# A change to a kernel

A Trainium2 kernel in Tile for eight cores. Each change is traced through the code before it is run; then its result is given, and at the end why.

## The inputs

From the reference program:

~~~python
kernel_name = 'mk_flamingo_gated_d2_seqx_r4_683667'
~~~

The reference program's inputs, by name, type and shape, before any split over the cores:

~~~text
x: bfloat16 [8, 256, 256]
ctx_1024: bfloat16 [8, 256, 256]
g_xattn: bfloat16 [2]
g_ffn: bfloat16 [2]
L0_ffn_gate_w: bfloat16 [32, 256]
L0_ffn_gate_bias: bfloat16 [32]
L0_ffn_w_gate: bfloat16 [32, 128, 256]
L0_ffn_w_up: bfloat16 [32, 128, 256]
L0_ffn_w_down: bfloat16 [32, 256, 128]
L0_ffn_sh_gate: bfloat16 [256, 256]
L0_ffn_sh_up: bfloat16 [256, 256]
L0_ffn_sh_down: bfloat16 [256, 256]
L1_xattn_Wq: bfloat16 [256, 256]
L1_xattn_bq: bfloat16 [256]
L1_xattn_Wk: bfloat16 [256, 256]
L1_xattn_bk: bfloat16 [256]
L1_xattn_Wv: bfloat16 [256, 256]
L1_xattn_bv: bfloat16 [256]
L1_xattn_Wo: bfloat16 [256, 256]
L1_xattn_bo: bfloat16 [256]
L1_ffn_gate_w: bfloat16 [2, 256]
L1_ffn_w1: bfloat16 [2, 256, 1024]
L1_ffn_b1: bfloat16 [2, 1024]
L1_ffn_w2: bfloat16 [2, 1024, 256]
L1_ffn_b2: bfloat16 [2, 256]
L1_ffn_sw1: bfloat16 [256, 1024]
L1_ffn_sb1: bfloat16 [1024]
L1_ffn_sw2: bfloat16 [1024, 256]
L1_ffn_sb2: bfloat16 [256]
~~~

## The kernel

This version passes the check below. Parts that the changes do not touch are left out, as marked.

~~~python
import numpy as np
import ml_dtypes
from concourse import mybir, bass
BF = mybir.dt.bfloat16
F32 = mybir.dt.float32
ACTF = mybir.ActivationFunctionType
ALU = mybir.AluOpType
AX = mybir.AxisListType
NEG = -1.0e30
I32 = mybir.dt.int32
RSQ_MAGIC = float(0x5F3759DF - (1 << 22))
GROUPS = [list(range(8))]
# ... lines 13 to 21 left out
def _constants():
    i = np.arange(128)
    ident = np.eye(128)
# ... lines 25 to 28 left out
    t0h, t1h = b(t0), b(t1)
    t0l, t1l = b(t0 - t0h.astype(np.float64)), b(t1 - t1h.astype(np.float64))
# ... lines 31 to 43 left out
def kernel(tc, ins, outs):
    ET = mybir.EngineType
    with tc.manual_schedule(engines={ET.PE, ET.Activation, ET.DVE, ET.SP}):
        _body(tc, ins, outs)
def _body(tc, ins, outs):
    nc = tc.nc
    V, S, P, T, D = nc.vector, nc.scalar, nc.gpsimd, nc.tensor, nc.sync
    out = outs[0]
    cst_np, offs = _constants()
    cst_d = nc.inline_tensor(cst_np, name="cst")
    with (
        tc.sbuf_pool(name="keep", bufs=1) as kp,
# ... lines 56 to 63 stand in the diff
        def abank(dt=F32, name="a"):
            return pa.tile([128, 512 if dt == F32 else 1024], dt, name=name, tag="a")
        def obank(dt=F32, name="o"):
            return po.tile([128, 512 if dt == F32 else 1024], dt, name=name, tag="o")
        def K(shape, dt, name):
            return kp.tile(shape, dt, name=name)
        def cp(eng, o, i):
            if eng is S:
                S.copy(o, i)
            else:
                eng.tensor_copy(o, i)
        def mm(o, l, r, start, stop):
            T.matmul(o, l, r, start=start, stop=stop, skip_group_check=True)
        x_sb = K([128, 2, 256], BF, "x_sb")
        c_sb = K([128, 2, 256], BF, "c_sb")
# ... lines 79 to 86 stand in the diff
        gts = K([128, 4], F32, "gts")
        graw = K([128, 4], BF, "graw")
        P.dma_start(out=graw[:, 0:2], in_=ins["g_xattn"][:].partition_broadcast(128))
        P.dma_start(out=graw[:, 2:4], in_=ins["g_ffn"][:].partition_broadcast(128))
        gbias = K([128, 32], BF, "gbias")
        P.dma_start(out=gbias[:], in_=ins["L0_ffn_gate_bias"][:].partition_broadcast(128))
        D.dma_start(out=gw[:], in_=ins["L0_ffn_gate_w"][:, :])
        weg = K([128, 4, 256], BF, "weg")
        weu = K([128, 4, 256], BF, "weu")
        wed = K([128, 4, 256], BF, "wed")
        D.dma_start(out=weg[:], in_=ins["L0_ffn_w_gate"].rearrange("e i h -> i e h"))
        D.dma_start(out=weu[:], in_=ins["L0_ffn_w_up"].rearrange("e i h -> i e h"))
        D.dma_start(out=wed[:], in_=ins["L0_ffn_w_down"].rearrange("e (p a) i -> p e (a i)", a=2))
        shg = K([128, 2, 256], BF, "shg")
        shu = K([128, 2, 256], BF, "shu")
        shd = K([128, 2, 256], BF, "shd")
        wk = K([128, 2, 256], BF, "wk")
        wv = K([128, 2, 256], BF, "wv")
        wq = K([128, 2, 256], BF, "wq")
        wo = K([128, 2, 256], BF, "wo")
# ... lines 107 to 109 left out
        brow = K([8, 4, 32], BF, "brow")
        P.memset(brow[:].rearrange("r j d -> r (j d)"), 0.0)
        D.dma_start(out=brow[0:4, :, 0:16], in_=ins["L1_xattn_bq"].rearrange("(s j d) -> s j d", s=4, j=4))
        D.dma_start(out=brow[4:8, :, 0:16], in_=ins["L1_xattn_bk"].rearrange("(s j d) -> s j d", s=4, j=4))
        bvo = K([1, 2, 256], BF, "bvo")
        D.dma_start(out=bvo[0:1, 0, :], in_=ins["L1_xattn_bv"][:].unsqueeze(0))
        D.dma_start(out=bvo[0:1, 1, :], in_=ins["L1_xattn_bo"][:].unsqueeze(0))
        D.dma_start(out=cst[:, nT:], in_=cst_d[:, nT:])
        gw1b = K([128, 2, 256], BF, "gw1b")
        D.dma_start(out=gw1b[:].rearrange("p a f -> p (a f)"), in_=ins["L1_ffn_gate_w"].rearrange("a f -> (a f)").partition_broadcast(128))
        ones = K([128, 512], BF, "ones")
        V.memset(ones[:], 1.0)
        identf = K([128, 128], F32, "identf")
        wkT = K([128, 2, 4, 4, 32], BF, "wkT")
        wqT = K([128, 2, 4, 4, 32], BF, "wqT")
        vv = K([128, 2, 16, 17], BF, "vv")
        mpad = K([128, 2, 4, 128], BF, "mpad")
        P.tensor_copy(identf[:], ident)
        P.memset(wkT[:].rearrange("p c s j d -> p (c s j d)"), 0.0)
        P.memset(wqT[:].rearrange("p c s j d -> p (c s j d)"), 0.0)
        P.memset(vv[:].rearrange("p a h d -> p (a h d)"), 1.0)
        P.memset(mpad[:].rearrange("p a s c -> p (a s c)"), 0.0)
        w1 = K([128, 3, 2, 1024], BF, "w1")
# ... lines 133 to 176 stand in the diff
        csq = K([128, 2, 256], F32, "csq")
        chi = K([128, 2, 256], BF, "chi")
# ... lines 179 to 214 stand in the diff
            T.transpose(ps[:, c * 32:(c + 1) * 32], gw[:, c * 128:(c + 1) * 128], ident[:32, :32])
        S.copy(gwT[:].rearrange("p c e -> p (c e)"), ps[:, 0:64])
        shgT = K([128, 2, 256], BF, "shgT")
        shuT = K([128, 2, 256], BF, "shuT")
        shdT = K([128, 2, 256], BF, "shdT")
        wvT = K([128, 2, 256], BF, "wvT")
        woT = K([128, 2, 256], BF, "woT")
        wegT = K([128, 4, 2, 128], BF, "wegT")
        weuT = K([128, 4, 2, 128], BF, "weuT")
        wedT = K([128, 4, 256], BF, "wedT")
        def e_t(src, dst, e2, eng, bk):
# ... lines 226 to 230 left out
        def d_t(e2, eng, bk):
            ps = bk(BF, name="wtp")
            for ee in range(2):
                for a in range(2):
                    T.transpose(ps[:, (ee * 2 + a) * 128:(ee * 2 + a + 1) * 128], wed[:, e2 * 2 + ee, a * 128:(a + 1) * 128], ident)
            for ee in range(2):
                cp(eng, wedT[:, e2 * 2 + ee, :].rearrange("i (p a) -> i a p", a=2), ps[:, ee * 256:(ee + 1) * 256].rearrange("i (a p) -> i a p", a=2))
        def sq_t(src, dst, eng, bk):
            ps = bk(BF, name="wtp")
            for c in range(2):
                for o in range(2):
                    T.transpose(ps[:, c * 256 + o * 128:c * 256 + (o + 1) * 128], src[:, o, c * 128:(c + 1) * 128], ident)
            cp(eng, dst[:].rearrange("p c o -> p (c o)"), ps[:, 0:512])
        def sq_tp(src, dst, scale, bk):
            ps = bk(BF, name="wtp")
            for c in range(2):
                for o in range(2):
                    T.transpose(ps[:, c * 256 + o * 128:c * 256 + (o + 1) * 128], src[:, o, c * 128:(c + 1) * 128], ident)
            for c in range(2):
                S.activation(dst[:, c, :, :, 0:16], ps[:, c * 256:(c + 1) * 256].rearrange("p (s j d) -> p s j d", s=4, j=4), ACTF.Copy, scale=scale)
        e_t(weg, wegT, 0, S, gbank)
        e_t(weg, wegT, 1, S, gbank)
        e_t(weu, weuT, 0, S, gbank)
        e_t(weu, weuT, 1, S, gbank)
        def h_t(tt):
            tps = abank(name="tps")
            for c in range(2):
# ... lines 258 to 265 stand in the diff
            incs = [cc.remote_dma_broadcast_einops(
                every[:, tt].rearrange("p r c t -> p r (c t)"), hhi[:, tt].rearrange("p c t -> p (c t)"),
                remote_sem=cc.sems[tt], repeat="R p f -> S p R f") for tt in range(2)]
            for tt in range(2):
                cc.wait_inc(cc.sems[tt], incs[tt], acquire=[every[:, tt]])
        lg = obank(name="lg")
        n = 0
        for tt in range(2):
            for c in range(2):
                for hh in (hhi, hlo):
                    mm(lg[:, tt * 32:(tt + 1) * 32], hh[:, tt, c, :], gwT[:, c, :], n == 0, n == 7)
# ... lines 277 to 321 stand in the diff
        cb = K([128, 2, 4, 8, 128], BF, "cb")
        def comb_exchange():
            for tt in range(2):
                T.transpose(cps[0:32, tt * 128:(tt + 1) * 128], comb[:, tt, :], identf[:])
            S.copy(combT[:].rearrange("e a t -> e (a t)"), cps[0:32, 0:256])
            with tc.collective(replica_groups=GROUPS, shared_outs=[call[:, :, :, :]], sems=1) as cc:
                inc = 0
                for tt in range(2):
                    inc += cc.remote_dma_broadcast_einops(
                        call[tt], combT[:, tt, :], remote_sem=cc.sems[0], rearrange="R (S e) t -> S e R t")
                cc.wait_inc(cc.sems[0], inc, acquire=[call[:, :, :, :]])
            for tt in range(2):
# ... lines 334 to 373 stand in the diff
        obs = {}
        def gu(tt, u):
            q, e = u // 4, u % 4
            GU = gbank(name="GU")
            hr = every[:, tt, 2 * q:2 * q + 2]
            for half, w_ in ((0, wegT), (1, weuT)):
# ... lines 380 to 386 stand in the diff
        a2s = {}
        def scale(tt, u):
            q, e = u // 4, u % 4
            a2 = mp.tile([128, 256], BF, name="a2")
            V.tensor_tensor(a2[:], a1s[tt, u][:], cb[:, tt, e, 2 * q:2 * q + 2, :].rearrange("p r t -> p (r t)"), ALU.mult)
            a2s[tt, u] = a2
        def down(tt, u, ev):
            q, e = u // 4, u % 4
            if e == 0:
                obs[tt, q] = obank()
            ob, a2 = obs[tt, q], a2s[tt, u]
            for r in range(2):
                mm(ob[:, r * 256:(r + 1) * 256], a2[:, r * 128:(r + 1) * 128], wedT[:, e, :], e == 0 and r == 0, e == 3 and r == 1)
            if e == 3:
                cp(ev(q), send[:, tt, 2 * q:2 * q + 2, :].rearrange("p r f -> p (r f)"), ob[:])
        def exchange(tt):
            with tc.collective(replica_groups=GROUPS, shared_outs=[part[:, tt]], sems=1) as cc:
                inc = cc.remote_dma_broadcast_einops(part[:, tt], send[:, tt], remote_sem=cc.sems[0], rearrange="R p S f -> S p R f")
# ... lines 405 to 524 stand in the diff
            mm(fo[:, 0:256], ones[0:3, 0:128], b2r[:], True, False)
            order = (4, 5, 0, 1, 2, 3)
            hds = []
            def f2(i):
                for k in range(4):
                    mm(fo[:, 0:256], hds[i][:, k, :], w2[:, order[i] * 4 + k, :], False, i == 5 and k == 3)
            for i, g in enumerate(order):
                ps = gbank(name="hid")
                hd = wp.tile([128, 4, 128], BF, name="hd", tag="hd", bufs=6)
                hds.append(hd)
                for k in range(4):
                    kk = g * 4 + k
                    e, col = kk // 8, (kk % 8) * 128
                    for c in range(2):
                        mm(ps[:, k * 128:(k + 1) * 128], w1[:, e, c, col:col + 128], yT[:, e, c, :], k == 0 and c == 0, k == 3 and c == 1)
                for k in range(4):
                    kk = g * 4 + k
                    if engs[k] == "S":
                        S.activation(hd[:, k, :], ps[:, k * 128:(k + 1) * 128], ACTF.Relu, bias=b1c[:, kk:kk + 1])
                    else:
# ... lines 545 to 551 stand in the diff
            with tc.collective(replica_groups=GROUPS, shared_outs=[oall[:, tt]], sems=1) as cc:
# ... lines 553 to 633 stand in the diff
~~~

## The check

Each version is built for the chip and then run in the instruction-level simulator with its race detector on. The run must end, and the outputs must be finite and agree with the reference within bounds. A version can fail by a data race, a semaphore race, a deadlock, NaN or inf, wrong values, a read of memory that it has not written, or a refusal by the build. The simulator fills memory that was never written with NaN and refuses most reads of bytes that still belong to an earlier tile. Tile gives a tile its slot at its first write; tiles of one tag take their slots in the order in which the code first writes them, while other ready work may be reordered; a deadlock over slots is found when the kernel is built.

## Change 1, to the kernel above

~~~diff
--- before.py
+++ after.py
@@ -56,8 +56,8 @@
         tc.sbuf_pool(name="work", bufs=2) as wp,
         tc.sbuf_pool(name="moe", bufs=6) as mp,
         tc.psum_pool(name="psg", bufs=3) as pg,
-        tc.psum_pool(name="psa", bufs=3) as pa,
-        tc.psum_pool(name="pso", bufs=2) as po,
+        tc.psum_pool(name="psa", bufs=4) as pa,
+        tc.psum_pool(name="pso", bufs=1) as po,
     ):
         def gbank(dt=F32, name="g"):
             return pg.tile([128, 512 if dt == F32 else 1024], dt, name=name, tag="g")
@@ -79,8 +79,8 @@
         cst = K([128, cst_np.shape[1]], BF, "cst_sb")
         gw = K([32, 256], BF, "gw")
         nT = offs[4][1]
+        D.dma_start(out=x_sb[:], in_=ins["x"][0].rearrange("(a p) f -> p a f", p=128))
         D.dma_start(out=c_sb[:], in_=ins["ctx_1024"][0].rearrange("(a p) f -> p a f", p=128))
-        D.dma_start(out=x_sb[:], in_=ins["x"][0].rearrange("(a p) f -> p a f", p=128))
         D.dma_start(out=cst[:, 0:nT], in_=cst_d[:, 0:nT])
         C = [cst[:, a:b] for a, b in offs]
         t0h, t0l, t1h, t1l, ident, mS0, mS1, mT, mB = C
@@ -133,44 +133,45 @@
         w2 = K([128, 24, 256], BF, "w2")
         b1r = K([24, 128], BF, "b1r")
         b2r = K([3, 256], BF, "b2r")
-        def load_ffn(gate):
-            P.tensor_copy(b1r[0:1, 0:1], gate)
-            P.tensor_copy(b2r[0:1, 0:1], gate)
-            for e in range(3):
+        def load_ffn(gate, first):
+            if first:
+                D.dma_start(out=b1r[0:16, :], in_=ins["L1_ffn_b1"].rearrange("e (k p) -> (e k) p", p=128))
+                D.dma_start(out=b1r[16:24, :], in_=ins["L1_ffn_sb1"].rearrange("(k p) -> k p", p=128))
+                D.dma_start(out=b2r[0:2, :], in_=ins["L1_ffn_b2"][:, :])
+                D.dma_start(out=b2r[2:3, :], in_=ins["L1_ffn_sb2"][:].unsqueeze(0))
+            for e in ((2,) if first else (0, 1)):
                 P.tensor_copy(w1[0:1, e, 0, 0:1], gate)
                 P.tensor_copy(w2[0:1, 8 * e, 0:1], gate)
-            D.dma_start(out=b1r[0:16, :], in_=ins["L1_ffn_b1"].rearrange("e (k p) -> (e k) p", p=128))
-            D.dma_start(out=b1r[16:24, :], in_=ins["L1_ffn_sb1"].rearrange("(k p) -> k p", p=128))
-            D.dma_start(out=b2r[0:2, :], in_=ins["L1_ffn_b2"][:, :])
-            D.dma_start(out=b2r[2:3, :], in_=ins["L1_ffn_sb2"][:].unsqueeze(0))
-            for e in range(2):
-                D.dma_start(out=w1[:, e], in_=ins["L1_ffn_w1"][e].rearrange("(c p) h -> p c h", p=128))
-                D.dma_start(out=w2[:, 8 * e:8 * e + 8], in_=ins["L1_ffn_w2"][e].rearrange("(k p) f -> p k f", p=128))
-            D.dma_start(out=w1[:, 2], in_=ins["L1_ffn_sw1"].rearrange("(c p) h -> p c h", p=128))
-            D.dma_start(out=w2[:, 16:24], in_=ins["L1_ffn_sw2"].rearrange("(k p) f -> p k f", p=128))
-        def rsqrt(rs, var, n, name):
-            vh = wp.tile([128, n], F32, name="vh_" + name)
-            na = wp.tile([128, n], F32, name="na_" + name)
-            V.tensor_scalar(vh[:], var, 1e-5, 0.5, ALU.add, ALU.mult)
-            V.tensor_scalar(rs.bitcast(I32), vh[:].bitcast(I32), -0.5, RSQ_MAGIC, ALU.mult, ALU.add)
-            for _ in range(2):
-                V.tensor_tensor(na[:], rs, rs, ALU.mult)
-                V.tensor_tensor(na[:], na[:], vh[:], ALU.mult)
-                V.scalar_tensor_tensor(rs, na[:], 1.5, rs, ALU.subtract, ALU.mult)
-        def stats(src, name):
-            st = wp.tile([128, 6], F32, name="st_" + name)
-            mv = wp.tile([128, 2], F32, name="mv_" + name)
-            rs = wp.tile([128, 1], F32, name="rs_" + name)
-            V.bn_stats(st[:], src)
-            V.bn_aggr(mv[:], st[:])
+                w1d = ins["L1_ffn_sw1"] if e == 2 else ins["L1_ffn_w1"][e]
+                w2d = ins["L1_ffn_sw2"] if e == 2 else ins["L1_ffn_w2"][e]
+                D.dma_start(out=w1[:, e], in_=w1d.rearrange("(c p) h -> p c h", p=128))
+                D.dma_start(out=w2[:, 8 * e:8 * e + 8], in_=w2d.rearrange("(k p) f -> p k f", p=128))
+        def rsqrt(rs, var, name):
             vh = wp.tile([128, 1], F32, name="vh_" + name)
             na = wp.tile([128, 1], F32, name="na_" + name)
-            V.tensor_scalar(vh[:], mv[:, 1:2], 1e-5, 0.5, ALU.add, ALU.mult)
-            V.tensor_scalar(rs[:].bitcast(I32), vh[:].bitcast(I32), -0.5, RSQ_MAGIC, ALU.mult, ALU.add)
+            V.tensor_scalar(vh[:], var, 1e-5, 0.5, ALU.add, ALU.mult)
+            yield
+            V.tensor_scalar(rs.bitcast(I32), vh[:].bitcast(I32), -0.5, RSQ_MAGIC, ALU.mult, ALU.add)
+            yield
             for _ in range(2):
-                V.scalar_tensor_tensor(na[:], rs[:], vh[:], rs[:], ALU.mult, ALU.mult)
-                V.scalar_tensor_tensor(rs[:], na[:], 1.5, rs[:], ALU.subtract, ALU.mult)
-            return mv, rs
+                V.scalar_tensor_tensor(na[:], rs, vh[:], rs, ALU.mult, ALU.mult)
+                yield
+                V.scalar_tensor_tensor(rs, na[:], 1.5, rs, ALU.subtract, ALU.mult)
+                yield
+        def rsqrt_act(rs, var):
+            S.activation(rs, var, ACTF.Ln, bias=eps[:])
+            S.activation(rs, rs, ACTF.Exp, scale=-0.5)
+        def run(g, n=1000):
+            for _ in range(n):
+                if next(g, "end") == "end":
+                    return False
+            return True
+        def robin(*gs):
+            gs = list(gs)
+            while gs:
+                gs = [g for g in gs if run(g, 1)]
+        eps = K([128, 1], F32, "eps")
+        V.memset(eps[:], 1e-5)
         wps = obank(name="warm")
         for _ in range(5):
             mm(wps[:], ones[:, 0:128], ones[:], True, True)
@@ -179,36 +180,56 @@
         clo = K([128, 2, 256], BF, "clo")
         for a in range(2):
             S.activation(csq[:, a, :], c_sb[:, a, :], ACTF.Square)
-        for a in range(2):
-            V.tensor_tensor(chi[:, a, :], c_sb[:, a, :], c_sb[:, a, :], ALU.mult)
-        for a in range(2):
-            V.tensor_tensor(clo[:, a, :], csq[:, a, :], chi[:, a, :], ALU.subtract)
-        Rps = [abank(name="Rps"), gbank(name="Rps")]
-        for n, (m, c_) in enumerate(((t0h, chi), (t0l, chi), (t0h, clo))):
-            mm(Rps[0][:, 0:256], m, c_[:, 0, :], n == 0, n == 2)
-        for n, (m, c_, a) in enumerate(((t1h, chi, 0), (t1l, chi, 0), (t1h, clo, 0), (t0h, chi, 1), (t0l, chi, 1), (t0h, clo, 1))):
-            mm(Rps[1][:, 0:256], m, c_[:, a, :], n == 0, n == 5)
         S.activation(gts[:], graw[:], ACTF.Tanh)
         tgx0, tgx1, tgf0, tgf1 = (gts[:, k:k + 1] for k in range(4))
-        st = K([128, 2, 6], F32, "st_a")
-        mva = K([128, 2, 2], F32, "mv_a")
-        rsa = K([128, 2], F32, "rs_a")
-        for tt in range(2):
-            V.bn_stats(st[:, tt, :], x_sb[:, tt, :])
-        for tt in range(2):
-            V.bn_aggr(mva[:, tt, :], st[:, tt, :])
-        rsqrt(rsa[:], mva[:, :, 1], 2, "a")
-        V.tensor_scalar(rsa[:], rsa[:], tgx0, None, ALU.mult)
         x1 = K([128, 2, 256], F32, "x1")
         hln = K([128, 2, 256], F32, "hln")
         hhi = K([128, 2, 2, 128], BF, "hhi")
         hlo = K([128, 2, 2, 128], BF, "hlo")
-        for tt in range(2):
+        mva = K([128, 2, 2], F32, "mv_a")
+        rsa = K([128, 2], F32, "rs_a")
+        Rps = [abank(name="Rps"), abank(name="Rps")]
+        def xstats(tt):
+            st = wp.tile([128, 6], F32, name="st_a")
+            V.bn_stats(st[:], x_sb[:, tt, :])
+            yield
+            V.bn_aggr(mva[:, tt, :], st[:])
+            yield
+            rs = rsa[:, tt:tt + 1]
+            yield from rsqrt(rs, mva[:, tt, 1:2], "a")
+            V.tensor_tensor(rs, rs, tgx0, ALU.mult)
+            yield
+        def csplit():
+            for a in range(2):
+                yield
+                V.tensor_tensor(chi[:, a, :], c_sb[:, a, :], c_sb[:, a, :], ALU.mult)
+            for a in range(2):
+                yield
+                V.tensor_tensor(clo[:, a, :], csq[:, a, :], chi[:, a, :], ALU.subtract)
+        robin(xstats(0), xstats(1), csplit())
+        for n, (m, c_) in enumerate(((t0h, chi), (t0l, chi), (t0h, clo))):
+            mm(Rps[0][:, 0:256], m, c_[:, 0, :], n == 0, n == 2)
+        for n, (m, c_, a) in enumerate(((t1h, chi, 0), (t1l, chi, 0), (t0h, chi, 1), (t0l, chi, 1), (t1h, clo, 0), (t0h, clo, 1))):
+            mm(Rps[1][:, 0:256], m, c_[:, a, :], n == 0, n == 5)
+        def ln0(tt):
+            if tt:
+                yield
+                yield
             tmp = wp.tile([128, 256], F32, name="tmpA")
             V.scalar_tensor_tensor(tmp[:], x_sb[:, tt, :], mva[:, tt, 0:1], Rps[tt][:, 0:256], ALU.subtract, ALU.mult)
+            yield
             V.scalar_tensor_tensor(x1[:, tt, :], tmp[:], rsa[:, tt:tt + 1], x_sb[:, tt, :], ALU.mult, ALU.add)
-            mv, rs = stats(x1[:, tt, :], "b")
+            yield
+            st = wp.tile([128, 6], F32, name="st_b")
+            mv = wp.tile([128, 2], F32, name="mv_b")
+            rs = wp.tile([128, 1], F32, name="rs_b")
+            V.bn_stats(st[:], x1[:, tt, :])
+            yield
+            V.bn_aggr(mv[:], st[:])
+            yield
+            yield from rsqrt(rs[:], mv[:, 1:2], "b")
             V.tensor_scalar(hln[:, tt, :], x1[:, tt, :], mv[:, 0:1], rs[:], ALU.subtract, ALU.mult)
+        robin(ln0(0), ln0(1))
         gwT = K([128, 2, 32], BF, "gwT")
         ps = obank(BF, name="gwtp")
         for c in range(2):
@@ -258,8 +279,12 @@
                 T.transpose(tps[:, c * 128:(c + 1) * 128], hln[:, tt, c * 128:(c + 1) * 128], identf[:])
             S.copy(hhi[:, tt].rearrange("p c t -> p (c t)"), tps[:, 0:256])
             V.tensor_tensor(hlo[:, tt].rearrange("p c t -> p (c t)"), tps[:, 0:256], hhi[:, tt].rearrange("p c t -> p (c t)"), ALU.subtract)
+        d_t(0, S, gbank)
+        d_t(1, S, gbank)
+        sq_t(shg, shgT, S, gbank)
         h_t(0)
-        d_t(0, S, gbank)
+        sq_t(shu, shuT, S, gbank)
+        sq_t(shd, shdT, S, gbank)
         h_t(1)
         every = K([128, 2, 8, 2, 128], BF, "every")
         with tc.collective(replica_groups=GROUPS, shared_outs=[every[:]], sems=2) as cc:
@@ -277,45 +302,69 @@
                     n += 1
         ex = wp.tile([128, 2, 32], F32, name="ex")
         S.activation(ex[:].rearrange("p a e -> p (a e)"), lg[:, 0:64], ACTF.Exp, scale=-1.0)
-        sc0 = wp.tile([128, 2, 32], F32, name="sc0")
-        V.tensor_scalar(ex[:], ex[:], 1.0, None, ALU.add)
-        V.reciprocal(sc0[:], ex[:])
-        sc = wp.tile([128, 2, 32], F32, name="sc")
-        V.tensor_tensor(sc[:], sc0[:], gbias[:].unsqueeze(1).to_broadcast([128, 2, 32]), ALU.add)
-        s4 = sc[:].rearrange("p a (g k) -> p (a g) k", k=4)
-        mx = wp.tile([128, 16, 2], F32, name="mx")
-        mn = wp.tile([128, 16, 2], F32, name="mn")
-        V.tensor_tensor(mx[:], s4[:, :, 0:2], s4[:, :, 2:4], ALU.max)
-        V.tensor_tensor(mn[:], s4[:, :, 0:2], s4[:, :, 2:4], ALU.min)
-        t1_ = wp.tile([128, 16], F32, name="t1_")
-        t2_ = wp.tile([128, 16], F32, name="t2_")
-        t3_ = wp.tile([128, 16], F32, name="t3_")
-        V.tensor_tensor(t1_[:], mx[:, :, 0], mx[:, :, 1], ALU.max)
-        V.tensor_tensor(t2_[:], mx[:, :, 0], mx[:, :, 1], ALU.min)
-        V.tensor_tensor(t3_[:], mn[:, :, 0], mn[:, :, 1], ALU.max)
-        V.tensor_tensor(t2_[:], t2_[:], t3_[:], ALU.max)
-        gsx = wp.tile([128, 2, 12], F32, name="gsx")
-        V.memset(gsx[:], 1.0e30)
-        V.tensor_tensor(gsx[:, :, 0:8], t1_[:].rearrange("p (a g) -> p a g", a=2), t2_[:].rearrange("p (a g) -> p a g", a=2), ALU.add)
-        comb = wp.tile([128, 2, 32], F32, name="comb")
-        for tt in range(2):
-            v8 = wp.tile([128, 8], F32, name="v8")
-            rep = wp.tile([128, 12], F32, name="rep")
-            V.max(v8[:], gsx[:, tt, :])
-            V.match_replace(rep[:], v8[:], gsx[:, tt, :], NEG)
-            msk = wp.tile([128, 8, 4], F32, name="msk")
-            V.scalar_tensor_tensor(msk[:], rep[:, 0:8].unsqueeze(2).to_broadcast([128, 8, 4]), NEG, sc[:, tt, :].rearrange("p (g k) -> p g k", k=4), ALU.is_equal, ALU.mult)
-            mskf = msk[:].rearrange("p g k -> p (g k)")
-            w8 = wp.tile([128, 8], F32, name="w8")
-            rep2 = wp.tile([128, 32], F32, name="rep2")
-            V.max(w8[:], mskf)
-            V.match_replace(rep2[:], w8[:], mskf, NEG)
-            ssum = wp.tile([128, 1], F32, name="ssum")
-            selw = wp.tile([128, 32], F32, name="selw")
-            V.scalar_tensor_tensor(selw[:], rep2[:], NEG, sc0[:, tt, :], ALU.is_equal, ALU.mult, accum_out=ssum[:])
-            V.tensor_scalar(ssum[:], ssum[:], 1e-20, None, ALU.add)
-            V.reciprocal(ssum[:], ssum[:])
-            V.tensor_scalar(comb[:, tt, :], selw[:], ssum[:], 2.5, ALU.mult, ALU.mult)
+        S.preload_act_table_set("silu_and_others")
+        load_ffn(every[0:1, 1, 7, 1, 0:1], True)
+        comb = K([128, 2, 32], F32, "comb")
+        def router():
+            sc0 = wp.tile([128, 2, 32], F32, name="sc0")
+            V.tensor_scalar(ex[:], ex[:], 1.0, None, ALU.add)
+            yield
+            V.reciprocal(sc0[:], ex[:])
+            yield
+            sc = wp.tile([128, 2, 32], F32, name="sc")
+            V.tensor_tensor(sc[:], sc0[:], gbias[:].unsqueeze(1).to_broadcast([128, 2, 32]), ALU.add)
+            yield
+            s4 = sc[:].rearrange("p a (g k) -> p (a g) k", k=4)
+            mx = wp.tile([128, 16, 2], F32, name="mx")
+            mn = wp.tile([128, 16, 2], F32, name="mn")
+            V.tensor_tensor(mx[:], s4[:, :, 0:2], s4[:, :, 2:4], ALU.max)
+            V.tensor_tensor(mn[:], s4[:, :, 0:2], s4[:, :, 2:4], ALU.min)
+            yield
+            t1_ = wp.tile([128, 16], F32, name="t1_")
+            t2_ = wp.tile([128, 16], F32, name="t2_")
+            t3_ = wp.tile([128, 16], F32, name="t3_")
+            V.tensor_tensor(t1_[:], mx[:, :, 0], mx[:, :, 1], ALU.max)
+            V.tensor_tensor(t2_[:], mx[:, :, 0], mx[:, :, 1], ALU.min)
+            V.tensor_tensor(t3_[:], mn[:, :, 0], mn[:, :, 1], ALU.max)
+            yield
+            V.tensor_tensor(t2_[:], t2_[:], t3_[:], ALU.max)
+            yield
+            gsx = wp.tile([128, 2, 12], F32, name="gsx")
+            V.memset(gsx[:, :, 8:12], 1.0e30)
+            V.tensor_tensor(gsx[:, :, 0:8], t1_[:].rearrange("p (a g) -> p a g", a=2), t2_[:].rearrange("p (a g) -> p a g", a=2), ALU.add)
+            yield
+            def pick(tt):
+                v8 = wp.tile([128, 8], F32, name="v8")
+                rep = wp.tile([128, 12], F32, name="rep")
+                V.max(v8[:], gsx[:, tt, :])
+                yield
+                V.match_replace(rep[:], v8[:], gsx[:, tt, :], NEG)
+                yield
+                msk = wp.tile([128, 8, 4], F32, name="msk")
+                V.scalar_tensor_tensor(msk[:], rep[:, 0:8].unsqueeze(2).to_broadcast([128, 8, 4]), NEG, sc[:, tt, :].rearrange("p (g k) -> p g k", k=4), ALU.is_equal, ALU.mult)
+                yield
+                mskf = msk[:].rearrange("p g k -> p (g k)")
+                w8 = wp.tile([128, 8], F32, name="w8")
+                rep2 = wp.tile([128, 32], F32, name="rep2")
+                V.max(w8[:], mskf)
+                yield
+                V.match_replace(rep2[:], w8[:], mskf, NEG)
+                yield
+                ssum = wp.tile([128, 1], F32, name="ssum")
+                selw = wp.tile([128, 32], F32, name="selw")
+                V.scalar_tensor_tensor(selw[:], rep2[:], NEG, sc0[:, tt, :], ALU.is_equal, ALU.mult, accum_out=ssum[:])
+                yield
+                V.tensor_scalar(ssum[:], ssum[:], 1e-20, None, ALU.add)
+                yield
+                V.reciprocal(ssum[:], ssum[:])
+                yield
+                V.tensor_scalar(comb[:, tt, :], selw[:], ssum[:], 2.5, ALU.mult, ALU.mult)
+            p0, p1 = pick(0), pick(1)
+            more = True
+            while more:
+                more = run(p0, 1)
+                more = run(p1, 1) or more
+                yield
         cps = obank(name="cps")
         combT = K([32, 2, 128], BF, "combT")
         call = nc.dram_tensor("call", [2, 4, 8, 128], BF)
@@ -334,40 +383,60 @@
                 for e in range(0, 4, 2):
                     D.dma_start(out=cb[:, tt, e:e + 2].rearrange("p e r t -> p (e r t)"),
                                 in_=call[tt, e:e + 2].rearrange("e r t -> (e r t)").partition_broadcast(128))
-            load_ffn(cb[0:1, 1, 3, 0, 0:1])
-        d_t(1, S, gbank)
-        sq_t(shg, shgT, S, gbank)
-        sq_t(shu, shuT, S, gbank)
-        sq_t(shd, shdT, S, gbank)
-        gps, ups = abank(name="sgp"), abank(name="sup")
-        for w_, ps in ((shgT, gps), (shuT, ups)):
-            for m in range(2):
-                for c in range(2):
-                    mm(ps[:, m * 256:(m + 1) * 256], w_[:, c, m * 128:(m + 1) * 128], hhi[:, :, c, :], m == 0 and c == 0, m == 1 and c == 1)
+            load_ffn(cb[0:1, 1, 3, 0, 0:1], False)
         ssg = mp.tile([128, 512], BF, name="ssg")
         sact = K([128, 2, 256], BF, "sact")
-        S.activation(ssg[:], gps[:], ACTF.Silu)
-        sq_tp(wk, wkT, 1.0, gbank)
         cT = K([128, 2, 256], BF, "cT")
-        sq_t(c_sb, cT, S, gbank)
-        ps = obank(BF, name="btp")
-        T.transpose(ps[:, 0:8], brow[:].rearrange("r j d -> r (j d)"), ident[:8, :8])
         bqk = K([128, 8], F32, "bqk")
         nrow = K([128, 1], F32, "nrow")
-        V.tensor_reduce(nrow[:], ident.rearrange("p (j d) -> p j d", d=32)[:, :, 16:17], AX.XY, ALU.add, negate=True)
-        V.tensor_copy(bqk[:], ps[:, 0:8])
-        V.tensor_scalar(bqk[:, 0:4], bqk[:, 0:4], 0.25, None, ALU.mult)
-        V.tensor_scalar(bqk[:, 4:8], bqk[:, 4:8], nrow[:], None, ALU.add)
-        V.tensor_tensor(sact[:].rearrange("p m t -> p (m t)"), ssg[:], ups[:], ALU.mult)
         kT = K([128, 4, 256], BF, "kT")
-        for s2 in range(2):
-            ps = abank(name="kps")
+        x1s = K([128, 2, 256], F32, "x1s")
+        def prep():
+            gps, ups = abank(name="sgp"), abank(name="sup")
+            for w_, ps in ((shgT, gps), (shuT, ups)):
+                for m in range(2):
+                    for c in range(2):
+                        mm(ps[:, m * 256:(m + 1) * 256], w_[:, c, m * 128:(m + 1) * 128], hhi[:, :, c, :], m == 0 and c == 0, m == 1 and c == 1)
+            S.activation(ssg[:], gps[:], ACTF.Silu)
+            yield
+            V.tensor_tensor(sact[:].rearrange("p m t -> p (m t)"), ssg[:], ups[:], ALU.mult)
+            sq_tp(wk, wkT, 1.0, abank)
+            yield
+            sq_t(c_sb, cT, S, abank)
+            ps = abank(BF, name="btp")
+            T.transpose(ps[:, 0:8], brow[:].rearrange("r j d -> r (j d)"), ident[:8, :8])
+            V.tensor_reduce(nrow[:], ident.rearrange("p (j d) -> p j d", d=32)[:, :, 16:17], AX.XY, ALU.add, negate=True)
+            V.tensor_copy(bqk[:], ps[:, 0:8])
+            yield
+            sq_t(wv, wvT, S, abank)
+            V.tensor_scalar(bqk[:, 0:4], bqk[:, 0:4], 0.25, None, ALU.mult)
+            V.tensor_scalar(bqk[:, 4:8], bqk[:, 4:8], nrow[:], None, ALU.add)
+            yield
+            for s2 in range(2):
+                ps = abank(name="kps")
+                for s_ in range(2):
+                    for c in range(2):
+                        mm(ps[:, s_ * 256:(s_ + 1) * 256], wkT[:, c, s2 * 2 + s_].rearrange("p j d -> p (j d)"), cT[:, c, :], s_ == 0 and c == 0, s_ == 1 and c == 1)
+                for s_ in range(2):
+                    S.activation(kT[:, s2 * 2 + s_, :], ps[:, s_ * 256:(s_ + 1) * 256], ACTF.Identity, bias=bqk[:, 4 + 2 * s2 + s_:5 + 2 * s2 + s_])
+                yield
+            ps = abank(name="vps")
             for s_ in range(2):
+                mm(ps[:, s_ * 256:(s_ + 1) * 256], ones[0:1, 0:128], bvo[0:1, 0, :], s_ == 0, False)
                 for c in range(2):
-                    mm(ps[:, s_ * 256:(s_ + 1) * 256], wkT[:, c, s2 * 2 + s_].rearrange("p j d -> p (j d)"), cT[:, c, :], s_ == 0 and c == 0, s_ == 1 and c == 1)
-            for s_ in range(2):
-                S.activation(kT[:, s2 * 2 + s_, :], ps[:, s_ * 256:(s_ + 1) * 256], ACTF.Identity, bias=bqk[:, 4 + 2 * s2 + s_:5 + 2 * s2 + s_])
-        comb_exchange()
+                    mm(ps[:, s_ * 256:(s_ + 1) * 256], cT[:, c, s_ * 128:(s_ + 1) * 128], wvT[:, c, :], False, s_ == 1 and c == 1)
+            S.copy(vv[:, :, :, 0:16], ps[:].rearrange("p (a h d) -> p a h d", a=2, d=16))
+            yield
+            sq_tp(wq, wqT, 0.25, abank)
+            yield
+            sq_t(wo, woT, S, abank)
+            yield
+            sps = abank(name="sps")
+            for tt in range(2):
+                for m in range(2):
+                    mm(sps[:, tt * 256:(tt + 1) * 256], sact[:, m, tt * 128:(tt + 1) * 128], shdT[:, m, :], tt == 0 and m == 0, tt == 1 and m == 1)
+            V.scalar_tensor_tensor(x1s[:].rearrange("p a f -> p (a f)"), sps[:], tgf0, x1[:].rearrange("p a f -> p (a f)"), ALU.mult, ALU.add)
+            yield
         send = K([128, 2, 8, 256], BF, "send")
         part = K([128, 2, 8, 256], BF, "part")
         a1s = {}
@@ -380,7 +449,7 @@
                 for c in range(2):
                     mm(GU[:, half * 256:half * 256 + 256], w_[:, e, c, :], hr[:, :, c, :], half == 0 and c == 0, half == 1 and c == 1)
             sg = mp.tile([128, 256], BF, name="sg")
-            a1 = mp.tile([128, 256], BF, name="a1", bufs=22)
+            a1 = mp.tile([128, 256], BF, name="a1", bufs=26)
             S.activation(sg[:], GU[:, 0:256], ACTF.Silu)
             V.tensor_tensor(a1[:], sg[:], GU[:, 256:512], ALU.mult)
             a1s[tt, u] = a1
@@ -405,120 +474,146 @@
                 cc.wait_inc(cc.sems[0], inc, acquire=[part[:, tt]])
         osend = K([128, 2, 256], BF, "osend")
         oall = K([128, 2, 8, 256], BF, "oall")
-        x1s = K([128, 2, 256], F32, "x1s")
         x2s, q2s, x3s, yTs = {}, {}, {}, {}
-        def att1(tt, B):
-            ps = B(name="red")
+        def layer1(tt, engs):
+            ps = gbank(name="red")
             for r in range(8):
                 mm(ps[:, 0:256], ident, part[:, tt, r, :], r == 0, r == 7)
-            yield
+            yield 1.3
             x2 = wp.tile([128, 256], F32, name="x2")
-            x2s[tt] = x2
             V.scalar_tensor_tensor(x2[:], ps[:, 0:256], tgf0, x1s[:, tt, :], ALU.mult, ALU.add)
-            mv, rs = stats(x2[:], "c")
-            yield
+            st = wp.tile([128, 6], F32, name="st_c")
+            mv = wp.tile([128, 2], F32, name="mv_c")
+            rs = wp.tile([128, 1], F32, name="rs_c")
+            V.bn_stats(st[:], x2[:])
+            V.bn_aggr(mv[:], st[:])
+            mS = mS1 if tt else mS0
+            k0 = 64 * tt
+            sbk = {}
+            def smask(r, j):
+                sbk[r, j] = abank(name="S")
+                mm(sbk[r, j][:, 0:384].rearrange("p (s k) -> p s k", s=2), ident, mS.unsqueeze(1).to_broadcast([128, 2, 192]), True, False)
+            for j in range(4):
+                smask(0, j)
+            yield 1.0
+            rsqrt_act(rs[:], mv[:, 1:2])
+            yield 0.7
             xn = wp.tile([128, 256], BF, name="xn")
             V.tensor_scalar(xn[:], x2[:], mv[:, 0:1], rs[:], ALU.subtract, ALU.mult)
-            yield
-            ps = B(BF, name="xtp")
+            yield 0.45
+            ps = gbank(BF, name="xtp")
             for c in range(2):
                 T.transpose(ps[:, c * 128:(c + 1) * 128], xn[:, c * 128:(c + 1) * 128], ident)
             xnT = wp.tile([128, 2, 128], BF, name="xnT")
             S.copy(xnT[:].rearrange("p c t -> p (c t)"), ps[:, 0:256])
-            yield
-            qps = B(name="qps")
+            yield 0.8
+            qps = gbank(name="qps")
             for s_ in range(4):
                 for c in range(2):
                     mm(qps[:, s_ * 128:(s_ + 1) * 128], wqT[:, c, s_].rearrange("p j d -> p (j d)"), xnT[:, c, :], s_ == 0 and c == 0, s_ == 3 and c == 1)
-            yield
+            yield 0.7
             q1 = wp.tile([128, 4, 128], BF, name="q1")
             bq_b = bqk[:, 0:4].unsqueeze(2).to_broadcast([128, 4, 128])
             V.tensor_tensor(q1[:], qps[:].rearrange("p (s t) -> p s t", s=4), bq_b, ALU.add)
-            yield
-            mS = mS1 if tt else mS0
-            k0 = 64 * tt
-            for rnd in range(2):
+            yield 0.75
+            def smm(r, j, s_):
+                mm(sbk[r, j][:, s_ * 192:(s_ + 1) * 192], q1[32 * j:32 * j + 32, r * 2 + s_, :], kT[32 * j:32 * j + 32, r * 2 + s_, k0:k0 + 192], False, s_ == 1)
+            for s_ in range(2):
                 for j in range(4):
-                    sb_ = B(name="S")
-                    mm(sb_[:, 0:384].rearrange("p (s k) -> p s k", s=2), ident, mS.unsqueeze(1).to_broadcast([128, 2, 192]), True, False)
-                    for s_ in range(2):
-                        mm(sb_[:, s_ * 192:(s_ + 1) * 192], q1[32 * j:32 * j + 32, rnd * 2 + s_, :], kT[32 * j:32 * j + 32, rnd * 2 + s_, k0:k0 + 192], False, s_ == 1)
-                    V.tensor_reduce(mpad[:, tt, rnd * 2:rnd * 2 + 2, 32 * j + 16], sb_[:, 0:384].rearrange("p (s k) -> p s k", s=2), AX.X, ALU.max)
-                    yield
-            mps = B(name="mps")
+                    smm(0, j, s_)
+            yield 0.5
+            for r in range(2):
+                for j in range(4):
+                    V.tensor_reduce(mpad[:, tt, r * 2:r * 2 + 2, 32 * j + 16], sbk[r, j][:, 0:384].rearrange("p (s k) -> p s k", s=2), AX.X, ALU.max)
+                    yield 0.47
+                    if r == 0:
+                        smask(1, j)
+                        for s_ in range(2):
+                            smm(1, j, s_)
+            mps = gbank(name="mps")
             for s_ in range(4):
                 mm(mps[:, s_ * 128:(s_ + 1) * 128], mpad[:, tt, s_, :], ident, s_ == 0, s_ == 3)
+            sak = []
+            for j in range(4):
+                sak.append(abank(name="SA"))
+                mm(sak[j][:].rearrange("p (s k) -> p s k", s=4), ident, mT.unsqueeze(1).to_broadcast([128, 4, 128]), True, False)
+            yield 0.5
             q2 = wp.tile([128, 4, 128], BF, name="q2")
             V.tensor_tensor(q2[:], q1[:], mps[:].rearrange("p (s t) -> p s t", s=4), ALU.add)
-            q2s[tt] = q2
-            yield
-        def att2(tt):
-            x2, q2 = x2s[tt], q2s[tt]
+            yield 0.8
             pA = wp.tile([128, 4, 4, 128], BF, name="pA")
             pB = wp.tile([128, 4, 4, 64], BF, name="pB")
+            for s_ in range(4):
+                for j in range(4):
+                    mm(sak[j][:, s_ * 128:(s_ + 1) * 128], kT[32 * j:32 * j + 32, s_, 128 * tt:128 * tt + 128], q2[32 * j:32 * j + 32, s_, :], False, s_ == 3)
+            yield 0.5
+            kb0, q0, pb = (128, 64, 0) if tt == 0 else (64, 0, 64)
+            sbb = []
             for j in range(4):
-                sa_ = abank(name="SA")
-                mm(sa_[:].rearrange("p (s k) -> p s k", s=4), ident, mT.unsqueeze(1).to_broadcast([128, 4, 128]), True, False)
+                S.activation(pA[:, j].rearrange("p s q -> p (s q)"), sak[j][:], ACTF.Exp)
+                yield 0.48
+                sbb.append(abank(name="SB"))
+                mm(sbb[j][pb:pb + 64, 0:256].rearrange("p (s k) -> p s k", s=4), ident[pb:pb + 64, pb:pb + 64], mB[pb:pb + 64, :].unsqueeze(1).to_broadcast([64, 4, 64]), True, False)
                 for s_ in range(4):
-                    mm(sa_[:, s_ * 128:(s_ + 1) * 128], kT[32 * j:32 * j + 32, s_, 128 * tt:128 * tt + 128], q2[32 * j:32 * j + 32, s_, :], False, s_ == 3)
-                S.activation(pA[:, j].rearrange("p s q -> p (s q)"), sa_[:], ACTF.Exp)
-                yield
-            kb0, q0, pb = (128, 64, 0) if tt == 0 else (64, 0, 64)
-            for j in range(4):
-                sb_ = abank(name="SB")
-                mm(sb_[pb:pb + 64, 0:256].rearrange("p (s k) -> p s k", s=4), ident[pb:pb + 64, pb:pb + 64], mB[pb:pb + 64, :].unsqueeze(1).to_broadcast([64, 4, 64]), True, False)
-                for s_ in range(4):
-                    mm(sb_[pb:pb + 64, s_ * 64:(s_ + 1) * 64], kT[32 * j:32 * j + 32, s_, kb0:kb0 + 64], q2[32 * j:32 * j + 32, s_, q0:q0 + 64], False, s_ == 3)
-                S.activation(pB[pb:pb + 64, j].rearrange("p s q -> p (s q)"), sb_[pb:pb + 64, 0:256], ACTF.Exp)
-                yield
-            pv = abank(name="pv")
+                    mm(sbb[j][pb:pb + 64, s_ * 64:(s_ + 1) * 64], kT[32 * j:32 * j + 32, s_, kb0:kb0 + 64], q2[32 * j:32 * j + 32, s_, q0:q0 + 64], False, s_ == 3)
+            pv = gbank(name="pv")
             pv3 = pv[:, 0:272].rearrange("p (h d) -> p h d", d=17)
             for n in range(16):
                 h = (n % 4) * 4 + n // 4
                 mm(pv3[:, h, :], pA[:, h % 4, h // 4, :], vv[:, tt, h, :], n == 0, False)
+            for j in range(4):
+                S.activation(pB[pb:pb + 64, j].rearrange("p s q -> p (s q)"), sbb[j][pb:pb + 64, 0:256], ACTF.Exp)
+                yield 0.26
             for n in range(16):
                 h = (n % 4) * 4 + n // 4
                 mm(pv3[q0:q0 + 64, h, :], pB[pb:pb + 64, h % 4, h // 4, :], vv[pb:pb + 64, 1 - tt, h, :], False, n == 15)
-            yield
+            yield 0.7
             rec = wp.tile([128, 16, 1], F32, name="rec")
             V.reciprocal(rec[:], pv3[:, :, 16:17])
             cx = wp.tile([128, 16, 16], BF, name="cx")
             V.tensor_tensor(cx[:], pv3[:, :, 0:16], rec[:].to_broadcast([128, 16, 16]), ALU.mult)
-            yield
-            ps = obank(BF, name="cxtp")
+            yield 0.8
+            ps = gbank(BF, name="cxtp")
             for c in range(2):
                 T.transpose(ps[:, c * 128:(c + 1) * 128], cx[:].rearrange("p h d -> p (h d)")[:, c * 128:(c + 1) * 128], ident)
             cxT = wp.tile([128, 2, 128], BF, name="cxT")
             S.copy(cxT[:].rearrange("p c t -> p (c t)"), ps[:, 0:256])
-            yield
-            ps = obank(name="aps")
+            yield 0.8
+            ps = gbank(name="aps")
             mm(ps[:, 0:256], ones[0:1, 0:128], bvo[0:1, 1, :], True, False)
             for c in range(2):
                 mm(ps[:, 0:256], cxT[:, c, :], woT[:, c, :], False, c == 1)
-            yield
+            yield 0.6
             x3 = wp.tile([128, 256], F32, name="x3")
             x3s[tt] = x3
             V.scalar_tensor_tensor(x3[:], ps[:, 0:256], tgx1, x2[:], ALU.mult, ALU.add)
-            mv, rs = stats(x3[:], "d")
-            yield
+            st = wp.tile([128, 6], F32, name="st_d")
+            mv = wp.tile([128, 2], F32, name="mv_d")
+            rs = wp.tile([128, 1], F32, name="rs_d")
+            V.bn_stats(st[:], x3[:])
+            V.bn_aggr(mv[:], st[:])
+            yield 1.0
+            rsqrt_act(rs[:], mv[:, 1:2])
             junk = wp.tile([128, 256], F32, name="junk")
             sd = wp.tile([128, 1], F32, name="sd")
             V.scalar_tensor_tensor(junk[:], x3[:], mv[:, 0:1], gwd[:], ALU.subtract, ALU.mult, accum_out=sd[:])
+            yield 0.7
             r0 = wp.tile([128, 1], F32, name="r0")
-            V.tensor_scalar(r0[:], sd[:], 0.0, rs[:], ALU.is_ge, ALU.mult)
             y = wp.tile([128, 2, 256], BF, name="y")
             V.tensor_scalar(y[:, 1, :], x3[:], mv[:, 0:1], rs[:], ALU.subtract, ALU.mult)
+            V.tensor_scalar(r0[:], sd[:], 0.0, rs[:], ALU.is_ge, ALU.mult)
             V.tensor_scalar(y[:, 0, :], x3[:], mv[:, 0:1], r0[:], ALU.subtract, ALU.mult)
-            yield
-            ps = obank(BF, name="ytp")
-            for k in (2, 3, 0, 1):
-                T.transpose(ps[:, k * 128:(k + 1) * 128], y[:, k // 2, (k % 2) * 128:(k % 2 + 1) * 128], ident)
+            yield 0.5
             yT = wp.tile([128, 3, 2, 128], BF, name="yT")
             yTs[tt] = yT
-            S.copy(yT[:, 2].rearrange("p c t -> p (c t)"), ps[:, 256:512])
-            V.tensor_copy(yT[:, 0].rearrange("p c t -> p (c t)"), ps[:, 0:256])
+            for w_, dst in ((1, 2), (0, 0)):
+                ps = gbank(BF, name="ytp")
+                for c in range(2):
+                    T.transpose(ps[:, c * 128:(c + 1) * 128], y[:, w_, c * 128:(c + 1) * 128], ident)
+                cp(S if w_ else V, yT[:, dst].rearrange("p c t -> p (c t)"), ps[:, 0:256])
             V.tensor_tensor(yT[:, 1], yT[:, 2], yT[:, 0], ALU.subtract)
-            yield
+            yield 0.8
+            yield from ffn(tt, engs)
         def ffn(tt, engs):
             yT = yTs[tt]
             fo = obank(name="fo")
@@ -545,7 +640,7 @@
                         V.tensor_scalar(hd[:, k, :], ps[:, k * 128:(k + 1) * 128], b1c[:, kk:kk + 1], 0.0, ALU.add, ALU.max)
                 if i >= 2:
                     f2(i - 2)
-                yield
+                yield 0.9
             f2(4)
             f2(5)
             V.scalar_tensor_tensor(osend[:, tt, :], fo[:, 0:256], tgf1, x3s[tt][:], ALU.mult, ALU.add)
@@ -553,81 +648,48 @@
                 inc = cc.remote_dma_broadcast_einops(oall[:, tt], osend[:, tt, :], remote_sem=cc.sems[0], repeat="R p f -> S p R f")
                 cc.wait_inc(cc.sems[0], inc, acquire=[oall[:, tt]])
             D.dma_start(out=out[:, tt * 128:(tt + 1) * 128, :].rearrange("r p f -> p r f"), in_=oall[:, tt])
-            yield
-        def run(g, n=1000):
-            for _ in range(n):
-                if next(g, "end") == "end":
-                    return
-        late = []
-        def late_prep():
-            sq_t(wv, wvT, S, abank)
-            yield
-            ps = abank(name="vps")
-            for s_ in range(2):
-                mm(ps[:, s_ * 256:(s_ + 1) * 256], ones[0:1, 0:128], bvo[0:1, 0, :], s_ == 0, False)
-                for c in range(2):
-                    mm(ps[:, s_ * 256:(s_ + 1) * 256], cT[:, c, s_ * 128:(s_ + 1) * 128], wvT[:, c, :], False, s_ == 1 and c == 1)
-            S.copy(vv[:, :, :, 0:16], ps[:].rearrange("p (a h d) -> p a h d", a=2, d=16))
-            yield
-            sq_tp(wq, wqT, 0.25, abank)
-            yield
-            sq_t(wo, woT, S, abank)
-            yield
-            sps = abank(name="sps")
-            for tt in range(2):
-                for m in range(2):
-                    mm(sps[:, tt * 256:(tt + 1) * 256], sact[:, m, tt * 128:(tt + 1) * 128], shdT[:, m, :], tt == 0 and m == 0, tt == 1 and m == 1)
-            V.scalar_tensor_tensor(x1s[:].rearrange("p a f -> p (a f)"), sps[:], tgf0, x1[:].rearrange("p a f -> p (a f)"), ALU.mult, ALU.add)
-            yield
-        lp = late_prep()
-        for u in range(16):
-            gu(0, u)
-            if u >= 11:
-                run(lp, 1)
+            yield 0.1
         gwd = K([128, 256], F32, "gwd")
         P.tensor_tensor(gwd[:], gw1b[:, 0, :], gw1b[:, 1, :], ALU.subtract)
+        b1c = K([128, 24], F32, "b1c")
+        R, lp = router(), prep()
+        run(lp, 1)
+        exchanged = False
+        for u in range(22):
+            gu(u // 16, u % 16)
+            if not run(R, 2) and not exchanged:
+                exchanged = True
+                comb_exchange()
+            run(lp, 1)
+        run(lp)
         scale(0, 0)
         scale(0, 1)
         for u in range(16):
             if u + 2 < 16:
                 scale(0, u + 2)
             down(0, u, lambda q: V if q % 2 else S)
+            if u % 4 == 3:
+                gu(1, 6 + u // 2 - 1)
+                gu(1, 6 + u // 2)
         exchange(0)
-        b1c = K([128, 24], F32, "b1c")
-        A1 = att1(0, abank)
-        for u in range(3):
-            gu(1, u)
+        gu(1, 14)
+        gu(1, 15)
+        S.preload_act_table_set("natural_log_exp_and_others")
+        ps = abank(BF, name="b1tp")
+        T.transpose(ps[:, 0:24], b1r[:], ident[:24, :24])
+        V.tensor_copy(b1c[:], ps[:, 0:24])
         scale(1, 0)
         scale(1, 1)
         for u in range(16):
-            if u + 3 < 16:
-                gu(1, u + 3)
             if u + 2 < 16:
                 scale(1, u + 2)
-            down(1, u, lambda q: S)
-            if u == 1:
-                ps = abank(BF, name="b1tp")
-                T.transpose(ps[:, 0:24], b1r[:], ident[:24, :24])
-                V.tensor_copy(b1c[:], ps[:, 0:24])
-            if u >= 3:
-                run(A1, 2 if u in (9, 10, 11, 12) else 1)
-        run(A1)
+            down(1, u, lambda q: V if q % 2 else S)
         exchange(1)
-        A2 = att2(0)
-        B1 = att1(1, gbank)
-        run(A2, 14)
-        run(B1, 2)
-        run(A2)
-        run(B1, 5)
-        F0 = ffn(0, "SSSS")
-        for _ in range(4):
-            run(B1, 2)
-            run(F0, 1)
-        run(B1)
-        B2 = att2(1)
-        for _ in range(3):
-            run(B2, 3)
-            run(F0, 1)
-        run(F0)
-        run(B2)
-        run(ffn(1, "SVSV"))
+        streams = [[0.0, layer1(0, "SSVS")], [4.0, layer1(1, "SVSV")]]
+        while streams:
+            st_ = min(streams, key=lambda z: z[0])
+            d = next(st_[1], None)
+            if d is None:
+                streams.remove(st_)
+            else:
+                st_[0] += d
~~~

### Trace

1. The diff, hunk by hunk.
 - Pools: `psa` goes from 3 to 4 slots, `pso` from 2 to 1; `psg` stays at 3. 3 + 4 + 1 = 8 banks.
 - Loads: the `x_sb` and `c_sb` DMAs swap places.
 - `load_ffn(gate, first)` is split in two; `rsqrt` becomes a generator; `rsqrt_act` (Ln, Exp), `robin` and `eps` are new.
 - Start: `xstats`, `csplit` and `ln0` run round-robin; both `Rps` come from tag "a".
 - `sq_t` and `d_t` move in front of and between the `h_t` calls.
 - Router: now a generator; `comb` moves to `keep`; `gsx` is memset only in columns 8:12; the first `load_ffn` is gated on `every`.
 - `prep()` merges the shared-expert, k, v, q and o preparation, on tag "a". `a1` bufs goes from 22 to 26.
 - `att1`/`att2` become `layer1(tt, engs)`, with S, SA and SB on tag "a", the rest on "g", and `fo` on "o" through `ffn`.
 - Driver: two `layer1` streams merged by accumulated times, starting at 0.0 and 4.0.

2. Early tiles. Do the interleaved `xstats(0)` and `xstats(1)` exhaust the two slots of `st_a`, `vh_a` and `na_a`? Each stream takes one of each, and `bufs=2`. `ln0(0)` and `ln0(1)` likewise use two each of `tmpA`, `st_b`, `mv_b`, `rs_b`, `vh_b`, `na_b`. No third tile is written. `eps` is memset before any `rsqrt_act`. In `csplit`, `chi` is written before `clo` reads it, and both before the `Rps` matmuls. This holds.

3. `gsx`: columns 8:12 come from the memset and 0:8 from the ADD, so `V.max(v8[:], gsx[:, tt, :])` reads 12 written columns. The two `pick` generators use two slots per tag. `comb` is complete when `run(R, 2)` returns False: 7 yields plus about ten pick rounds at 2 per trip ends well before u = 21, so `comb_exchange()` is called within the 22 trips, before `scale(0, 0)` reads `cb`.

4. `load_ffn`. `e = 2` goes first, gated by a copy from `every`; `e = 0, 1` come after the exchange. w1 and w2 are all covered: `w2[:, 16:24]` for e = 2, `0:8` and `8:16` for the others. b1r rows 0:16 and 16:24 and b2r rows 0:2 and 2:3 are loaded in the first call, and `b1tp` reads b1r later. No gap.

5. Slots of `a1`: 22 tiles from the first loop. At u = 3 the code writes `gu(1, 6)` and `gu(1, 7)`, at u = 7 units 8 and 9, u = 11 units 10 and 11, u = 15 units 12 and 13, then 14 and 15. That is 32 tiles over 26 slots. Tile 27 is unit (1, 10), written at u = 11, when units 0 to 13 of tt = 0 are already scaled. `a2` is at most 3 deep against 6. This closes.

6. `pso` with one slot, up to the streams: `warm`, `gwtp`, `lg`, `cps`, then `obs`. `lg` is freed by the Exp into `ex` before `cps` is written. `cps` is freed by the `S.copy` before `down(0, 0)`. `obs[0, 0]` is freed by `cp` at u = 3 before the matmul of u = 4. All in code order.

7. `psa` in `prep`: `sgp` and `sup` are two tiles, consumed by the Silu and the multiply. Each later tile has its reader in the same chunk. Four slots suffice.

8. Now the two streams. The driver picks the smaller time, runs one chunk, and adds the yielded number. Stream 0, chunk starts:
 - 0.0 `red`
 - 1.3 `x2`, stats, `smask(0, j)` for j = 0..3
 - 2.3 `rsqrt_act`
 - 3.0 `xn`
 - 3.45 `xtp`
 - 4.25 `qps`
 - 4.95 `q1`
 - 5.70 the `smm(0, j, s_)` matmuls
 - 6.2 first `tensor_reduce` of `sbk[0, 0]`

 Stream 1: 4.0 `red`, then 4.0 + 1.3 = 5.3 `smask(0, j)` for j = 0..3.

9. Question: how many "a" tiles are live at 5.3? Stream 0's `smask` does `sbk[r, j] = abank(name="S")` and a matmul into it, so j = 0..3 hold four slots from 1.3 on. Their later accessors are `smm` (5.70) and `V.tensor_reduce(mpad[...], sbk[r, j]...)` (6.2 onward). None has been issued at 5.3. All four slots of `bufs=4` are held.

10. Does the driver really take stream 1 at 5.3 first? After stream 0's `q1` chunk the times are 5.70 and 5.3, and `min(streams, key=lambda z: z[0])` takes 5.3. So in code order stream 1's first `smask` matmul on TensorE precedes stream 0's `smm(0, 0, 0)`.

11. Can TensorE run the later `smm` first? `tc.manual_schedule(engines={ET.PE, ET.Activation, ET.DVE, ET.SP})` names PE, read here as keeping its code order. The Trainium skill's TensorE page says that MATMULs stay in program order and only weight loads are pulled ahead, so nothing on the chip reorders them either. The cycle is:
 - stream 1's S matmul waits for an "a" slot;
 - that slot waits for the `tensor_reduce` of stream 0;
 - that reduce waits for `smm` of stream 0;
 - `smm` stands behind the waiting matmul on PE.

 There is no other free bank of this tag: `b1tp` and the `prep` tiles are already released, and S was placed in their slots. The cycle does not close.

12. A second place, on tag "o". Stream 0 enters `ffn` at 20.62 and writes `fo`; with six yields of 0.9, the chunk with `f2(4)`, `f2(5)` and the `osend` read starts at 26.02. Stream 1 enters `ffn` at 24.62 and its `mm(fo[:, 0:256], ones[0:3, 0:128], b2r[:], True, False)` needs the only `pso` slot. It stands on PE before stream 0's last `f2` calls. This is the same kind of cycle, with one slot for two live accumulators.

13. Other places in the streams. Masks write whole `[0:384]`, `[0:512]` and SB quadrant ranges with start True before `smm` (for S) and the later `mm` calls (for SA and SB) accumulate with start False, so the written bits are set. `pv` opens over all 128 partitions and the pB matmuls accumulate in one 64-partition half. `pB` is read only in the rows written. `b1c` is copied before the streams start. These look sound for values, but they are met only after the first cycle.

14. Weighing. The S-tile cycle of steps 8 to 11 follows from fixed yields and a fixed slot count, hence is met on every schedule that keeps PE in code order; the `fo` cycle is a second, independent instance. The remaining doubt is whether the builder may move PE work ahead despite `manual_schedule`. The forecast is a deadlock over PSUM slots, found when the kernel is built.

Verdict before the run: it deadlocks (chance of passing: 10 in 100).

### Result

The version deadlocked.

~~~text
concourse.bass_interp.DeadlockException: Deadlock detected!
Tile S_1045 (needed by I-1046, InstMatmult from kernel.py::76) is waiting for a slot of tag 'a' of pool 'psa' (bufs=4); all of that tag's slots are held by S_1001, S_1003, S_1005, S_1007.
If the tiles on a line above must be live at the same time, raise bufs= for their tag or give some of them another tag.
Core 0, ins I-1048, InstMatmult from kernel.py::76 deadlocked waiting for instruction I-1046, InstMatmult from kernel.py::76 to start in instruction I-1048
Core 0, ins I-1050, InstMatmult from kernel.py::76 deadlocked waiting for instruction I-1048, InstMatmult from kernel.py::76 to start in instruction I-1050
Core 0, ins I-1058, InstMatmult from kernel.py::76 deadlocked waiting for instruction I-1054, InstMatmult from concourse/kernels/
~~~

## Trying a fix

Steps 8 to 11 found this, and step 12 its `fo` counterpart. S_1045 in I-1046 is stream 1's first S tile; S_1001, S_1003, S_1005 and S_1007 are stream 0's `sbk[0, j]`, whose `smm` calls come later. The start value 4.0 brings about both overlaps.

~~~diff
--- before.py
+++ after.py
@@ -686,5 +686,5 @@
             down(1, u, lambda q: V if q % 2 else S)
         exchange(1)
-        streams = [[0.0, layer1(0, "SSVS")], [4.0, layer1(1, "SVSV")]]
+        streams = [[0.0, layer1(0, "SSVS")], [14.0, layer1(1, "SVSV")]]
         while streams:
             st_ = min(streams, key=lambda z: z[0])
~~~

Stream 0 issues its last reader of tag "a" at 14.46, and stream 1 first writes that tag at 15.3. The single `fo` is read at 26.02 and next opened at 34.62. Tag "g" keeps at most one tile per stream across a yield, against three slots, and tiles of `work` are at most two. No tile is added. What remains is a fault elsewhere that the deadlock hid, in the left-out lines or the reordered start. Chance of passing: 85 in 100.

The patched version passed the check.

The run confirms that start 14.0 cures the deadlock for the check; it was not run on a chip. It adds more order than needed: stream 1's `red` to `q1` chunks are delayed too, and the overlap of the S and SB parts is given up. Holding stream 1 back only from its `smask` calls on is another place; it would have to keep the two `fo` tiles apart as well. "tiles of `work` are at most two" is false for `hd`: `bufs=6`, three live. The `fo` part was not tested alone.

## Why change 1 failed

The rule that decides is the slot count from the code plus the PE order that `manual_schedule` fixes: while all slots of its tag are held, no first write may stand on PE before a matmul that the readers of all the held slots still need. Before the change, `att1` wrote each S tile's mask and `mm` calls and issued its `tensor_reduce` between two yields, and `att2` did the same up to the Exp, so no "a" tile of either waited for a matmul of a later chunk.

On a chip. The build stops while the instructions are being ordered, so no program exists and nothing reaches a chip.

The trace in hindsight. The forecast was right, and steps 8 to 10 decided it: 5.3 falls before 5.70, with four slots held.

Step 11 is false at "The cycle does not close": its own four waits close, as the message shows. Step 11 also guessed that `manual_schedule` keeps PE order; the result bears that out for these matmuls.

Step 12 recounts as true of the failing version: 20.62, 24.62 and 26.02, one `pso` slot, though no run shows that second cycle. The patched version does not have it: stream 1 enters `ffn` at 34.62, after 26.02.

To carry over. When two generator streams sharing a tag are merged by estimated times, walk the merged order and check that no stream writes a new tile while all slots are held by tiles whose readers need matmuls issued later on the same engine, if `manual_schedule` fixes that engine's order.
